# Attention residual accumulated in PSUM, with the second layer norm's statistics taken from PSUM and the post-attention hand-offs between engines rearranged

A Trainium2 kernel in raw Bass, reviewed for correctness before it was run.

## The reference

~~~python
import numpy as np
import jax
import jax.numpy as jnp
def _softmax(x, axis=-1):
    return jax.nn.softmax(x, axis=axis)
def _gelu(x):
    return jax.nn.gelu(x, approximate=True)
def _silu(x):
    return jax.nn.silu(x)
def _sigmoid(x):
    return jax.nn.sigmoid(x)
def _layernorm(x, axis=-1, eps=1e-05):
    m = jnp.mean(x, axis=axis, keepdims=True)
    v = jnp.var(x, axis=axis, keepdims=True)
    return (x - m) / jnp.sqrt(v + eps)
def _scatter_add(tgt, idx, src, axis=0):
    return tgt.at[idx].add(src)
def _segment_sum(src, seg, n):
    return jax.ops.segment_sum(src, seg, n)
kernel_name = 'mk_flamingo_gated_d1_seqx_r8_c07e05'
def setup_inputs(seed: int=0):
    np.random.seed(seed)
    _w = jnp.asarray
    def _rec_inputs():
        import jax
        import jax.numpy as jnp
        _rk = jax.random.key(seed)
        x = 7.22e-05 + 1 * jax.random.normal(jax.random.fold_in(_rk, 1), (16, 56, 128), jnp.float32)
        _lenS = 56 - jax.random.randint(jax.random.fold_in(_rk, 7), (16,), 0, max(1, 56 // 4) + 1, jnp.int32)
        _lenS2 = 1500 - jax.random.randint(jax.random.fold_in(_rk, 8), (16,), 0, max(1, 1500 // 4) + 1, jnp.int32)
        _ctx_1024P = jax.random.normal(jax.random.fold_in(_rk, 11), (16, 16, 128), jnp.float32)
        _ctx_1024c = jax.random.dirichlet(jax.random.fold_in(_rk, 511), 0.3 * jnp.ones((16,), jnp.float32), (16, 1500))
        _ctx_1024t = jnp.einsum('bsk,bkd->bsd', _ctx_1024c, _ctx_1024P)
        _ctx_1024t = _ctx_1024t * jax.lax.rsqrt(jnp.mean(jnp.square(_ctx_1024t)) + 1e-12) * 0.953939
        ctx_1024 = 4.13588e-05 + 0.999923 * (_ctx_1024t + 0.3 * jax.random.normal(jax.random.fold_in(_rk, 611), (16, 1500, 128), jnp.float32))
        _g = jax.random.normal(jax.random.fold_in(_rk, 9001), (2, 1), jnp.float32)
        _g = jnp.sign(_g) * jnp.maximum(jnp.abs(_g), 1.0) + (_g == 0) * 1.0
        g_xattn = _g[0]
        g_ffn = _g[1]
        return (x, ctx_1024, g_xattn, g_ffn)
    x, ctx_1024, g_xattn, g_ffn = _rec_inputs()
    def _L0_xattn_setup():
        import jax, jax.numpy as jnp
        import numpy as np
        import math
        D_MODEL = 128
        NHEAD = 16
        FACTOR = 1
        B, L = (2, 512)
        def _autocorr_forward(query, key, value, Wq, bq, Wk, bk, Wv, bv, Wo, bo):
            Bq, Lq, d = query.shape
            Lk = key.shape[1]
            H = NHEAD
            Dk = d // H
            Q = (query @ Wq + bq).reshape(Bq, Lq, H, Dk).transpose(0, 2, 1, 3)
            K = (key @ Wk + bk).reshape(Bq, Lk, H, Dk).transpose(0, 2, 1, 3)
            V = (value @ Wv + bv).reshape(Bq, Lk, H, Dk).transpose(0, 2, 1, 3)
            if Lk > Lq:
                K = K[:, :, :Lq, :]
                V = V[:, :, :Lq, :]
            elif Lq > Lk:
                pad = [(0, 0), (0, 0), (0, Lq - Lk), (0, 0)]
                K = jnp.pad(K, pad)
                V = jnp.pad(V, pad)
            Lloc = Lq
            Qf = jnp.fft.rfft(Q, axis=2)
            Kf = jnp.fft.rfft(K, axis=2)
            corr = jnp.fft.irfft(Qf * jnp.conj(Kf), n=Lloc, axis=2)
            corr_mean = corr.mean(axis=-1)
            top_k = min(max(1, int(FACTOR * math.log(Lloc + 1))), Lloc)
            w, idx = jax.lax.top_k(corr_mean, top_k)
            w = jax.nn.softmax(w, axis=-1)
            ar = jnp.arange(Lloc)
            shifted = (ar[None, None, None, :] + idx[..., None]) % Lloc
            rolled = jnp.take_along_axis(V[:, :, None, :, :], shifted[..., None], axis=3)
            out = jnp.einsum('bhk,bhkld->bhld', w, rolled)
            out = out.transpose(0, 2, 1, 3).reshape(Bq, Lq, d)
            return out @ Wo + bo
        key = jax.random.key(seed)
        ks = jax.random.split(key, 12)
        s = 0.02
        inp = {'query': jax.random.normal(ks[0], (B, L, D_MODEL), dtype=jnp.float32), 'key': jax.random.normal(ks[1], (B, L, D_MODEL), dtype=jnp.float32), 'value': jax.random.normal(ks[2], (B, L, D_MODEL), dtype=jnp.float32), 'Wq': jax.random.normal(ks[3], (D_MODEL, D_MODEL), dtype=jnp.float32) * s, 'bq': jnp.zeros((D_MODEL,), dtype=jnp.float32), 'Wk': jax.random.normal(ks[4], (D_MODEL, D_MODEL), dtype=jnp.float32) * s, 'bk': jnp.zeros((D_MODEL,), dtype=jnp.float32), 'Wv': jax.random.normal(ks[5], (D_MODEL, D_MODEL), dtype=jnp.float32) * s, 'bv': jnp.zeros((D_MODEL,), dtype=jnp.float32), 'Wo': jax.random.normal(ks[6], (D_MODEL, D_MODEL), dtype=jnp.float32) * s, 'bo': jnp.zeros((D_MODEL,), dtype=jnp.float32)}
        return inp
    _L0_xattn_all = _L0_xattn_setup()
    _L0_xattn_in = {k: v for k, v in _L0_xattn_all.items() if k in ('Wq', 'bq', 'Wk', 'bk', 'Wv', 'bv', 'Wo', 'bo')}
    del _L0_xattn_all
    def _L0_ffn_setup():
        import jax, jax.numpy as jnp
        import numpy as np
        from jax import lax
        D = 128
        H = 512
        E = 8
        TOPK = 2
        key = jax.random.key(seed)
        ks = jax.random.split(key, 7)
        s = 0.02
        return {'x': jax.random.normal(ks[0], (2, 256, D), dtype=jnp.float32), 'W1': jax.random.normal(ks[1], (E, D, H), dtype=jnp.float32) * s, 'b1': jnp.zeros((E, H), dtype=jnp.float32), 'W2': jax.random.normal(ks[2], (E, H, D), dtype=jnp.float32) * s, 'b2': jnp.zeros((E, D), dtype=jnp.float32), 'Wr': jax.random.normal(ks[3], (D, E), dtype=jnp.float32) * s, 'br': jnp.zeros((E,), dtype=jnp.float32)}
    _L0_ffn_all = _L0_ffn_setup()
    _L0_ffn_in = {k: v for k, v in _L0_ffn_all.items() if k in ('W1', 'b1', 'W2', 'b2', 'Wr', 'br')}
    del _L0_ffn_all
    return {'x': x, 'ctx_1024': ctx_1024, 'g_xattn': g_xattn, 'g_ffn': g_ffn, 'L0_xattn_Wq': _L0_xattn_in['Wq'], 'L0_xattn_bq': _L0_xattn_in['bq'], 'L0_xattn_Wk': _L0_xattn_in['Wk'], 'L0_xattn_bk': _L0_xattn_in['bk'], 'L0_xattn_Wv': _L0_xattn_in['Wv'], 'L0_xattn_bv': _L0_xattn_in['bv'], 'L0_xattn_Wo': _L0_xattn_in['Wo'], 'L0_xattn_bo': _L0_xattn_in['bo'], 'L0_ffn_W1': _L0_ffn_in['W1'], 'L0_ffn_b1': _L0_ffn_in['b1'], 'L0_ffn_W2': _L0_ffn_in['W2'], 'L0_ffn_b2': _L0_ffn_in['b2'], 'L0_ffn_Wr': _L0_ffn_in['Wr'], 'L0_ffn_br': _L0_ffn_in['br']}
def reference(x, ctx_1024, g_xattn, g_ffn, L0_xattn_Wq, L0_xattn_bq, L0_xattn_Wk, L0_xattn_bk, L0_xattn_Wv, L0_xattn_bv, L0_xattn_Wo, L0_xattn_bo, L0_ffn_W1, L0_ffn_b1, L0_ffn_W2, L0_ffn_b2, L0_ffn_Wr, L0_ffn_br):
    import jax
    import jax.numpy as jnp
    def _L0_xattn_ref(query, key, value, Wq, bq, Wk, bk, Wv, bv, Wo, bo):
        import jax, jax.numpy as jnp
        import numpy as np
        import math
        D_MODEL = 128
        NHEAD = 16
        FACTOR = 1
        B, L = (2, 512)
        def _autocorr_forward(query, key, value, Wq, bq, Wk, bk, Wv, bv, Wo, bo):
            Bq, Lq, d = query.shape
            Lk = key.shape[1]
            H = NHEAD
            Dk = d // H
            Q = (query @ Wq + bq).reshape(Bq, Lq, H, Dk).transpose(0, 2, 1, 3)
            K = (key @ Wk + bk).reshape(Bq, Lk, H, Dk).transpose(0, 2, 1, 3)
            V = (value @ Wv + bv).reshape(Bq, Lk, H, Dk).transpose(0, 2, 1, 3)
            if Lk > Lq:
                K = K[:, :, :Lq, :]
                V = V[:, :, :Lq, :]
            elif Lq > Lk:
                pad = [(0, 0), (0, 0), (0, Lq - Lk), (0, 0)]
                K = jnp.pad(K, pad)
                V = jnp.pad(V, pad)
            Lloc = Lq
            Qf = jnp.fft.rfft(Q, axis=2)
            Kf = jnp.fft.rfft(K, axis=2)
            corr = jnp.fft.irfft(Qf * jnp.conj(Kf), n=Lloc, axis=2)
            corr_mean = corr.mean(axis=-1)
            top_k = min(max(1, int(FACTOR * math.log(Lloc + 1))), Lloc)
            w, idx = jax.lax.top_k(corr_mean, top_k)
            w = jax.nn.softmax(w, axis=-1)
            ar = jnp.arange(Lloc)
            shifted = (ar[None, None, None, :] + idx[..., None]) % Lloc
            rolled = jnp.take_along_axis(V[:, :, None, :, :], shifted[..., None], axis=3)
            out = jnp.einsum('bhk,bhkld->bhld', w, rolled)
            out = out.transpose(0, 2, 1, 3).reshape(Bq, Lq, d)
            return out @ Wo + bo
        return _autocorr_forward(query, key, value, Wq, bq, Wk, bk, Wv, bv, Wo, bo)
    def _L0_ffn_ref(x, W1, b1, W2, b2, Wr, br):
        import jax, jax.numpy as jnp
        import numpy as np
        from jax import lax
        D = 128
        H = 512
        E = 8
        TOPK = 2
        B, S, _ = x.shape
        xf = x.reshape(-1, D)
        logits = xf @ Wr + br
        topv, _ = lax.top_k(logits, TOPK)
        thresh = topv[:, TOPK - 1:TOPK]
        masked = jnp.where(logits >= thresh, logits, -jnp.inf)
        weights = jax.nn.softmax(masked, axis=-1)
        h = jax.nn.gelu(jnp.einsum('td,edh->eth', xf, W1) + b1[:, None, :], approximate=False)
        expert_out = jnp.einsum('eth,ehd->etd', h, W2) + b2[:, None, :]
        out = jnp.einsum('etd,te->td', expert_out, weights)
        return out.reshape(B, S, D)
    x = x + jnp.tanh(g_xattn[0]) * _L0_xattn_ref(_layernorm(x, axis=-1), ctx_1024, ctx_1024, L0_xattn_Wq, L0_xattn_bq, L0_xattn_Wk, L0_xattn_bk, L0_xattn_Wv, L0_xattn_bv, L0_xattn_Wo, L0_xattn_bo)
    x = x + jnp.tanh(g_ffn[0]) * _L0_ffn_ref(_layernorm(x, axis=-1), L0_ffn_W1, L0_ffn_b1, L0_ffn_W2, L0_ffn_b2, L0_ffn_Wr, L0_ffn_br)
    return x
_drawn_inputs = setup_inputs
def setup_inputs(seed=0):
    import zlib
    import numpy as np
    out = dict(_drawn_inputs(seed))
    spreads = {'L0_xattn_bq': (0.0, 2.0),
     'L0_xattn_bk': (0.0, 2.0),
     'L0_xattn_bv': (0.0, 0.413),
     'L0_xattn_bo': (0.0, 0.1),
     'L0_ffn_b1': (0.0, 0.498),
     'L0_ffn_b2': (0.0, 0.1),
     'L0_ffn_br': (0.0, 0.1)}
    factors = {'L0_xattn_Wq': 8.416, 'L0_xattn_Wk': 8.621}
    for name, (base, spread) in spreads.items():
        noise = np.random.default_rng([zlib.crc32(name.encode()), seed]).standard_normal(out[name].shape)
        drawn = base * np.exp(spread * noise) if base else spread * noise
        out[name] = jnp.asarray(drawn.astype(out[name].dtype))
    for name, factor in factors.items():
        out[name] = (out[name] * factor).astype(out[name].dtype)
    return out
~~~

## The kernel before

This version passed the check below.

~~~python
from contextlib import ExitStack
import numpy as np
import concourse.bass as bass
from concourse import mybir
F32 = mybir.dt.float32
F32R = mybir.dt.float32r
BF16 = mybir.dt.bfloat16
I32 = mybir.dt.int32
ALU = mybir.AluOpType
ACT = mybir.ActivationFunctionType
AX = mybir.AxisListType
B, L, D = 16, 56, 128
NH = 16
DK = D // NH
TOP = 4
LF = L + 8 - TOP
FILL, TAKEN = 3.0e38, -3.0e38
E, H = 8, 512
ROUTES = 3
HC = H // D
RING = 2
FILL_START, FILL_TOP, FILL_STEP, FILL_NORM = 9, 4, 3, 26
SLOTS = 3
NT = B // 2
PT = 2 * L
NF = L // 2 + 1
SP = 2 * NF
PS = 2 * SP
HT = NT // 2
HS = HT * PS
TOK = HT * PT
EPS = 1e-5
GUESS = float(0x5F1FFFF9)
STEP_A, STEP_B = 0.703952253, 0.703952253 * 2.38924456
A_FWD = 0
A_DC = A_FWD + PS
TAB_A = A_DC + NT
B_SUM = 0
B_INV = B_SUM + NH
B_MASK = B_INV + L
B_FWD1 = B_MASK + 2 * NH
B_IOTA = B_FWD1 + SP
B_OUT = B_IOTA + L
B_ID = B_OUT + PT
B_REP = B_ID + D
B_OWN = B_REP + D
TAB_B = B_OWN + NT
P_B2, P_B1, P_WR = 0, E, E + E * HC
PCOLS = P_WR + E
def tables():
    pos, freq, part = np.arange(L), np.arange(NF), np.arange(D)
    angle = 2 * np.pi * ((pos[:, None] * freq[None, :]) % L) / L
    cos, sin = np.cos(angle), np.sin(angle)
    fwd = np.concatenate([cos, sin], 1)
    both = np.where((freq == 0) | (freq == L // 2), 1.0, 2.0)[:, None]
    a, b = np.zeros((PT, TAB_A)), np.zeros((D, TAB_B))
    a[:L, A_FWD:A_FWD + SP] = fwd
    a[L:PT, A_FWD + SP:A_FWD + PS] = fwd
    a[0, A_DC:] = L
    b[:, B_SUM:B_SUM + NH] = part[:, None] // DK == np.arange(NH)
    back = np.concatenate([both * cos.T, both * sin.T]) / L
    for n in range(2):
        rows = slice(n * SP, (n + 1) * SP)
        b[rows, B_INV:B_INV + L] = back / DK
        b[rows, B_MASK + n * NH:B_MASK + (n + 1) * NH] = 1.0
        b[rows, B_OUT + n * L:B_OUT + (n + 1) * L] = back
    b[:L, B_FWD1:B_FWD1 + SP] = fwd
    b[:, B_IOTA:B_IOTA + L] = pos
    b[:, B_ID:B_ID + D] = np.eye(D)
    b[:, B_REP:B_REP + D] = part[:, None] % NH == part[None, :] // DK
    b[:, B_OWN:B_OWN + NT] = part[:, None] // NH == np.arange(NT)
    return a.astype(np.float32), b.astype(np.float32)
def build(nc, x, tab_ctx, w_attn, bias_rows, gates, shared_rows, cols, w_experts, tab_b, out, route_dram):
    with ExitStack() as stack:
        def sb(name, shape, dt=F32):
            return stack.enter_context(nc.sbuf_tensor(name, shape, dt))
        def sem(name):
            return stack.enter_context(nc.semaphore(name))
        ta_c = sb("ta_c", [PT, TAB_A + NT * D])
        ta = ta_c[:, 0:TAB_A]
        c_sb = ta_c[:, TAB_A:TAB_A + NT * D].rearrange("p (i d) -> p i d", d=D)
        tb = sb("tb", [D, TAB_B])
        x_sb = sb("x_sb", [PT, NT, D])
        wa_sb = sb("wa_sb", [D, 4, D])
        rows_sb = sb("rows_sb", [1, 3, D])
        shared = sb("shared", [PT, D + E])
        g_sb = sb("g_sb", [D, 2])
        col_sb = sb("col_sb", [D, PCOLS])
        we_sb = sb("we_sb", [D, RING, 2, H])
        filler = sb("filler", [D, 512], BF16)
        tanh_g = sb("tanh_g", [D, 2])
        xres = sb("xres", [PT, NT, D])
        stat = sb("stat", [PT, NT, 6])
        mv = sb("mv", [PT, NT, 2])
        var = sb("var", [PT, NT])
        rs_a = sb("rs_a", [PT, NT])
        rs_b = sb("rs_b", [PT, NT])
        rs_c = sb("rs_c", [PT, NT])
        rs_d = sb("rs_d", [PT, NT])
        rstd = sb("rstd", [PT, NT])
        shift = sb("shift", [PT, NT])
        xn = sb("xn", [PT, NT, D])
        cf = sb("cf", [D, 2, HS])
        xf = sb("xf", [D, 2, HS])
        kf = sb("kf", [D, 2, 2, HS])
        vf = sb("vf", [D, 2, 2, HS])
        prod = sb("prod", [D, 2, 2, HS])
        qk = sb("qk", [D, 2, HS])
        rsb = sb("rsb", [PS, NT, 2 * NH])
        corr_sb = sb("corr_sb", [D, 2, LF])
        top8 = sb("top8", [D, 2, 8])
        ntop = sb("ntop", [D, 2])
        cexp = sb("cexp", [D, 2, L])
        taken = sb("taken", [D, 2, LF])
        wraw = sb("wraw", [D, 2, L])
        wsum = sb("wsum", [D, 2])
        winv = sb("winv", [D, 2])
        wtau_t = sb("wtau_t", [L, 2, D])
        wown = sb("wown", [D, 2, NT, SP])
        tw = sb("tw", [D, 2, 2, HS])
        of = sb("of", [D, 2, HS])
        y_sb = sb("y_sb", [PS, NT, D])
        x2 = sb("x2", [PT, NT, D])
        logit = sb("logit", [PT, NT, E])
        ltop = sb("ltop", [PT, NT, 8])
        ldif = sb("ldif", [PT, NT, E])
        lmask = sb("lmask", [PT, NT, E])
        ltanh = sb("ltanh", [PT, NT, E])
        lnum = sb("lnum", [PT, NT, E])
        lden = sb("lden", [PT, NT, E])
        lrec = sb("lrec", [PT, NT, E])
        lexp = sb("lexp", [PT, NT, E])
        lsum = sb("lsum", [PT, NT])
        linv = sb("linv", [PT, NT])
        route = sb("route", [PT, NT, E])
        route_t = sb("route_t", [E, 2, TOK])
        route_b = sb("route_b", [D, ROUTES, 2, TOK])
        wr2 = sb("wr2", [D, 2 * E], F32R)
        xth = sb("xth", [D, 2, TOK], F32R)
        xtl = sb("xtl", [D, 2, TOK], F32R)
        weh = sb("weh", [D, E, 2, H], F32R)
        wel = sb("wel", [D, E, 2, H], F32R)
        hid = prod[:, :, :, :].rearrange("p k a s -> p (k a s)")[:, 0:4 * TOK].rearrange("p (s a t) -> p s a t", s=2, a=2)
        hidh = sb("hidh", [D, SLOTS, 2, TOK], F32R)
        hidl = sb("hidl", [D, SLOTS, 2, TOK], F32R)
        scaled = kf[:, :, 0, 0:TOK]
        acc = cf[:, :, 0:TOK]
        o_sb = sb("o_sb", [PT, NT, D])
        bank = stack.enter_context(nc.psum_tensor("bank", [D, 8, 512], F32))
        ident = tb[:, B_ID:B_ID + D]
        in_tb, in_wa = sem("in_tb"), sem("in_wa")
        in_c = [sem(f"in_c{half}") for half in range(2)]
        in_x = [sem(f"in_x{half}") for half in range(2)]
        in_rows, in_g, in_shared, in_cols = sem("in_rows"), sem("in_g"), sem("in_shared"), sem("in_cols")
        in_we = [sem(f"in_we{e}") for e in range(E)]
        dve = sem("dve_done")
        c_spec, cf_ok = sem("context_spectra"), sem("context_spectra_in_sbuf")
        norm_ok, xn_v, xn_s = sem("norm_factors"), sem("xn_by_vector"), sem("xn_by_scalar")
        x_spec, xf_ok = sem("x_spectra"), [sem("x_spectra_in_sbuf0"), sem("x_spectra_in_sbuf1")]
        k_proj, v_proj, q_proj = sem("k_projected"), sem("v_projected"), sem("q_projected")
        k_ok, v_ok = sem("k_in_sbuf"), sem("v_in_sbuf")
        qk_mul, heads, rsb_ok = sem("queries_times_keys"), sem("head_sums"), sem("head_sums_in_sbuf")
        corr, ntop_ok, cexp_ok = sem("correlations"), sem("top_found"), sem("correlation_exponentials")
        wraw_ok, wt_mm, wt_ok = sem("shift_weights"), sem("shift_weights_transposed"), sem("shift_weights_t_in_sbuf")
        ws_mm, wown_ok, warm_ok = sem("weight_spectra"), sem("weight_spectra_in_their_columns"), sem("filler_cleared")
        wrep, of_mul = sem("weight_spectra_repeated"), sem("weights_times_values")
        qk_ok = [sem(f"cross_spectra{half}") for half in range(2)]
        of_ok = [sem(f"output_spectra{half}") for half in range(2)]
        y_mm, y_ok, attn, x2_ok = sem("y_products"), sem("y_in_sbuf"), sem("attention_out"), sem("x2_ready")
        tanh_ok, xres_ok = sem("gates_ready"), sem("residual_with_bias")
        xt_mm, xth_ok, xt_ok = sem("x2_transposed"), sem("x2_lead"), sem("x2_split")
        wr_ok, logit_mm, ldif_ok, ltanh_ok = sem("router_split"), sem("logits"), sem("logit_differences"), sem("logit_tanh")
        route_ok, route_mm, route_sb, route_out = sem("routes"), sem("routes_transposed"), sem("routes_in_sbuf"), sem("routes_in_dram")
        in_route = [sem(f"route_weights_{e}") for e in range(E)]
        lead_s, lead_p, we_split, pool = sem("weights_lead_by_scalar"), sem("weights_lead_by_pool"), sem("weights_split"), sem("pool_done")
        h_mm, gelu_ok, hid_hi, hid_ok = sem("hidden_products"), sem("gelu_done"), sem("hidden_lead"), sem("hidden_split")
        y_expert, scaled_ok, acc_ok = sem("expert_products"), sem("expert_taken"), sem("experts_summed")
        last_half, sum_ok, back_mm, o_ok, stored = sem("last_expert_half"), sem("sum_complete"), sem("sum_transposed"), sem("result_ready"), sem("stored")
        BY_SCALAR = ((3, 6, 7), (3, 6))
        LEAD_BY_SCALAR = 2
        def spectra(t):
            return t.rearrange("p (b s f) -> p b s f", s=2, f=NF)
        def tiled(t):
            return t.rearrange("p (i d) -> p i d", d=D)
        OUT_PIECES = (slice(0, HT), slice(HT, HT + HT // 2), slice(HT + HT // 2, NT))
        def norm_counts(n, times):
            before = sum(len(tiles) for tiles in BY_SCALAR[:times])
            if n in BY_SCALAR[times]:
                return xn_s, before + BY_SCALAR[times].index(n) + 1
            return xn_v, times * NT - before + [i for i in range(NT) if i not in BY_SCALAR[times]].index(n) + 1
        IN_HALVES = (0, E * HC - 1)
        def parts(n):
            return [(0, slice(0, 1)), (1, slice(1, 2))] if n in IN_HALVES else [(0, slice(0, 2))]
        def upto(n, part=None):
            last = len(parts(n)) if part is None else part + 1
            return n + (1 if n > 0 else 0) + last
        def add_products(engine, products, out_, done, kinds=(0, 1)):
            for kind in kinds:
                p = spectra(products[:, kind, :])
                engine.tensor_tensor(spectra(out_)[:, :, kind, :], p[:, :, 0, :], p[:, :, 1, :], ALU.add).then_inc(done, 1)
        block = stack.enter_context(nc.Block())
        @block.sync
        def _(sp):
            mid = TAB_A + HT * D
            sp.dma_start(x_sb[:, 0:HT, :], x[:, 0:HT, :]).then_inc(in_x[0], 16)
            sp.dma_start(ta_c[:, 0:mid], tab_ctx[:, 0:mid]).then_inc(in_c[0], 16)
            sp.dma_start(wa_sb[:, :, :], w_attn).then_inc(in_wa, 16)
            sp.dma_start(rows_sb[:, :, :], bias_rows).then_inc(in_rows, 16)
            sp.dma_start(tb[:, :], tab_b).then_inc(in_tb, 16)
            def load_expert(e):
                if e >= RING:
                    sp.wait_ge(we_split, 2 * (e - RING + 1))
                sp.dma_start(we_sb[:, e % RING, :, :], w_experts[e]).then_inc(in_we[e], 16)
            for e in range(E - 1):
                load_expert(e)
            sp.wait_ge(route_sb, 2)
            sp.dma_start(route_dram, route_t[:, :, :]).then_inc(route_out, 16)
            sp.wait_ge(route_out, 16)
            for e in range(E):
                if e == ROUTES:
                    load_expert(E - 1)
                if e >= ROUTES:
                    sp.wait_ge(scaled_ok, 2 * (e - ROUTES + 1))
                sp.dma_start(route_b[:, e % ROUTES, :, :], route_dram[e:e + 1].broadcast_to([D, 2, TOK])).then_inc(in_route[e], 16)
            for k, tiles in enumerate(OUT_PIECES):
                sp.wait_ge(o_ok, k + 1)
                sp.dma_start(out[:, tiles, :], o_sb[:, tiles, :]).then_inc(stored, 16)
            sp.wait_ge(stored, 16 * len(OUT_PIECES))
        @block.gpsimd
        def _(gp):
            gp.wait_ge(in_cols, 16)
            gp.tensor_copy(wr2[:, 0:E], col_sb[:, P_WR:P_WR + E]).then_inc(pool, 1)
            gp.wait_ge(pool, 1)
            gp.tensor_tensor(wr2[:, E:2 * E], col_sb[:, P_WR:P_WR + E], wr2[:, 0:E].bitcast(F32), ALU.subtract).then_inc(wr_ok, 1)
            gp.wait_ge(qk_mul, 1)
            add_products(gp, prod[:, 0, :, :], qk[:, 0, :], qk_ok[0])
            gp.wait_ge(in_shared, 16)
            gp.wait_ge(tanh_ok, 1)
            gp.tensor_scalar(shared[:, 0:D], shared[:, 0:D], tanh_g[0:PT, 0:1], None, ALU.mult).then_inc(pool, 1)
            gp.wait_ge(pool, 2)
            gp.tensor_tensor(xres[:, :, :], x_sb[:, :, :], shared[:, 0:D].unsqueeze(1).broadcast_to([PT, NT, D]),
                             ALU.add).then_inc(xres_ok, 1)
            for e in range(E):
                gp.wait_ge(in_we[e], 16)
                for k in range(2):
                    if e < LEAD_BY_SCALAR:
                        gp.wait_ge(lead_s, 2 * e + k + 1)
                    else:
                        gp.tensor_copy(weh[:, e, k, :], we_sb[:, e % RING, k, :]).then_inc(lead_p, 1)
                        gp.wait_ge(lead_p, 2 * (e - LEAD_BY_SCALAR) + k + 1)
                    gp.tensor_tensor(wel[:, e, k, :], we_sb[:, e % RING, k, :], weh[:, e, k, :].bitcast(F32),
                                     ALU.subtract).then_inc(we_split, 1)
                if e == 0:
                    for half in range(2):
                        gp.wait_ge(of_mul, 2 * half + 1)
                        add_products(gp, tw[:, half, :, :], of[:, half, :], of_ok[half], kinds=(0,))
            for e in range(1, E - 1):
                for half in range(2):
                    gp.wait_ge(scaled_ok, 2 * e + half + 1)
                    gp.tensor_tensor(acc[:, half, :], acc[:, half, :], scaled[:, half, :], ALU.add).then_inc(acc_ok, 1)
        @block.scalar
        def _(act):
            act.dma_start(x_sb[:, HT:NT, :], x[:, HT:NT, :]).then_inc(in_x[1], 16)
            act.dma_start(ta_c[:, TAB_A + HT * D:], tab_ctx[:, TAB_A + HT * D:]).then_inc(in_c[1], 16)
            act.preload_act_table(ACT.Exp)
            act.dma_start(g_sb[:, :], gates.broadcast_to([D, 2])).then_inc(in_g, 16)
            act.dma_start(col_sb[:, :], cols).then_inc(in_cols, 16)
            act.dma_start(shared[:, :], shared_rows.broadcast_to([PT, D + E])).then_inc(in_shared, 16)
            for half in range(2):
                act.wait_ge(c_spec, half + 1)
                act.copy(cf[:, half, :], bank[:, half, 0:HS]).then_inc(cf_ok, 1)
            def normalise(src, times, tiles):
                act.wait_ge(norm_ok, times + 1)
                for i in tiles:
                    act.activation(xn[:, i, :], src[:, i, :], ACT.Identity, bias=shift[:, i:i + 1],
                                   scale=rstd[:, i:i + 1]).then_inc(xn_s, 1)
            def take(projected, first, spectrum, negated, done, half):
                act.wait_ge(projected, half + 1)
                src, changed = bank[:, first + half, 0:HS], spectra(spectrum[:, half, 1, :])
                act.copy(spectrum[:, half, 0, :], src)
                act.copy(changed[:, :, negated, :], spectra(src)[:, :, 1 - negated, :])
                act.activation(changed[:, :, 1 - negated, :], spectra(src)[:, :, negated, :], ACT.Copy,
                               scale=-1.0).then_inc(done, 1)
            normalise(x_sb, 0, BY_SCALAR[0][:1])
            take(k_proj, 4, kf, 1, k_ok, 0)
            normalise(x_sb, 0, BY_SCALAR[0][1:])
            act.wait_ge(x_spec, 2)
            act.copy(xf[:, 1, :], bank[:, 3, 0:HS]).then_inc(xf_ok[1], 1)
            take(k_proj, 4, kf, 1, k_ok, 1)
            act.wait_ge(in_g, 16)
            act.activation(tanh_g[:, :], g_sb[:, :], ACT.Tanh).then_inc(tanh_ok, 1)
            def lead(e, k):
                act.wait_ge(in_we[e], 16)
                act.copy(weh[:, e, k, :], we_sb[:, e % RING, k, :]).then_inc(lead_s, 1)
            lead(0, 0)
            lead(0, 1)
            take(v_proj, 6, vf, 0, v_ok, 0)
            take(v_proj, 6, vf, 0, v_ok, 1)
            for t in range(2):
                act.wait_ge(ntop_ok, t + 1)
                act.activation(cexp[:, t, :], corr_sb[:, t, 0:L], ACT.Exp, bias=ntop[:, t:t + 1]).then_inc(cexp_ok, 1)
            act.preload_act_table(ACT.Gelu)
            lead(1, 0)
            lead(1, 1)
            for half in range(2):
                act.wait_ge(y_mm, half + 1)
                act.copy(y_sb[:, half * HT:(half + 1) * HT, :], tiled(bank[0:PS, 4 + half, :])).then_inc(y_ok, 1)
            normalise(x2, 1, BY_SCALAR[1])
            for half in range(2):
                act.wait_ge(xt_mm, half + 1)
                act.copy(xth[:, half, :], bank[:, 6 + half, 0:TOK]).then_inc(xth_ok, 1)
            for n in range(E * HC):
                for part, halves in parts(n):
                    act.wait_ge(h_mm, upto(n, part))
                    if n >= 2:
                        act.wait_ge(hid_ok, upto(n - 2))
                    act.activation(hid[:, n % 2, halves, :], bank[:, 2 * (n % 2):2 * (n % 2) + 2, 0:TOK][:, halves, :], ACT.Gelu,
                                   bias=col_sb[:, P_B1 + n:P_B1 + n + 1]).then_inc(gelu_ok, 1)
                    act.wait_ge(gelu_ok, upto(n, part))
                    if n >= SLOTS:
                        act.wait_ge(y_expert, n - SLOTS + 1)
                    act.copy(hidh[:, n % SLOTS, halves, :], hid[:, n % 2, halves, :]).then_inc(hid_hi, 1)
                if n == 2:
                    act.wait_ge(ldif_ok, 1)
                    act.activation(ltanh[:, :, :], ldif[:, :, :], ACT.Tanh, scale=0.5).then_inc(ltanh_ok, 1)
        @block.vector
        def _(ve):
            count = [0]
            def mark(instruction):
                count[0] += 1
                instruction.then_inc(dve, 1)
            def settle():
                ve.wait_ge(dve, count[0])
            def link(instruction):
                mark(instruction)
                settle()
            ve.memset(filler[:, :], 0.0).then_inc(warm_ok, 1)
            def moments(src, tiles):
                for i in tiles:
                    mark(ve.bn_stats(stat[:, i, :], src[:, i, :]))
            def normalise(src, times):
                settle()
                for i in range(NT):
                    mark(ve.bn_aggr(mv[:, i, :], stat[:, i, :]))
                settle()
                link(ve.tensor_scalar(var[:, :], mv[:, :, 1], EPS, None, ALU.add))
                link(ve.tensor_scalar(rs_a[:, :].bitcast(I32), var[:, :].bitcast(I32), -0.5, GUESS, ALU.mult, ALU.add))
                link(ve.tensor_tensor(rs_b[:, :], rs_a[:, :], rs_a[:, :], ALU.mult))
                link(ve.scalar_tensor_tensor(out=rs_b[:, :], in0=rs_b[:, :], scalar=-STEP_A, in1=var[:, :],
                                             op0=ALU.mult, op1=ALU.mult))
                link(ve.scalar_tensor_tensor(out=rs_c[:, :], in0=rs_b[:, :], scalar=STEP_B, in1=rs_a[:, :],
                                             op0=ALU.add, op1=ALU.mult))
                link(ve.tensor_tensor(rs_b[:, :], rs_c[:, :], rs_c[:, :], ALU.mult))
                link(ve.tensor_tensor(rs_b[:, :], rs_b[:, :], var[:, :], ALU.mult))
                link(ve.tensor_scalar(rs_d[:, :], rs_b[:, :], 0.375, -1.25, ALU.mult, ALU.add))
                link(ve.tensor_tensor(rs_d[:, :], rs_d[:, :], rs_b[:, :], ALU.mult))
                link(ve.scalar_tensor_tensor(out=rstd[:, :], in0=rs_d[:, :], scalar=1.875, in1=rs_c[:, :],
                                             op0=ALU.add, op1=ALU.mult))
                ve.scalar_tensor_tensor(out=shift[:, :], in0=mv[:, :, 0], scalar=-1.0, in1=rstd[:, :],
                                        op0=ALU.mult, op1=ALU.mult).then_inc(norm_ok, 1)
                for i in range(NT):
                    if i not in BY_SCALAR[times]:
                        ve.tensor_scalar(xn[:, i, :], src[:, i, :], mv[:, i, 0:1], rstd[:, i:i + 1],
                                         ALU.subtract, ALU.mult).then_inc(xn_v, 1)
            for t in range(2):
                ve.memset(corr_sb[:, t, L:LF], FILL)
            for half in range(2):
                ve.wait_ge(in_x[half], 16)
                moments(x_sb, range(half * HT, (half + 1) * HT))
            normalise(x_sb, 0)
            def multiply(a, pair, products, multiplied):
                kinds = pair.shape[1]
                return ve.tensor_tensor(products, a.unsqueeze(1).broadcast_to([D, kinds, HS]), pair, ALU.mult).then_inc(multiplied, 1)
            ve.wait_ge(x_spec, 1)
            ve.tensor_copy(xf[:, 0, :], bank[:, 2, 0:HS]).then_inc(xf_ok[0], 1)
            for half in range(2):
                ve.wait_ge(q_proj, half + 1)
                ve.wait_ge(k_ok, half + 1)
                multiply(bank[:, half, 0:HS], kf[:, half, :, :], prod[:, half, :, :], qk_mul)
            ve.wait_ge(qk_mul, 2)
            add_products(ve, prod[:, 1, :, :], qk[:, 1, :], qk_ok[1])
            for half in range(2):
                ve.wait_ge(heads, half + 1)
                tiles = slice(half * HT, (half + 1) * HT)
                ve.tensor_tensor(rsb[:, tiles, :].rearrange("p i (n h) -> p i n h", n=2),
                                 bank[0:PS, 2 + half, 0:HT * NH].rearrange("p (i h) -> p i h", h=NH)
                                 .unsqueeze(2).broadcast_to([PS, HT, 2, NH]),
                                 tb[0:PS, B_MASK:B_MASK + 2 * NH].rearrange("p (n h) -> p n h", n=2)
                                 .unsqueeze(1).broadcast_to([PS, HT, 2, NH]), ALU.mult).then_inc(rsb_ok, 1)
            for t in range(2):
                ve.wait_ge(corr, t + 1)
                mark(ve.max(top8[:, t, :], bank[:, 4 + t, 0:L]))
                mark(ve.tensor_copy(corr_sb[:, t, 0:L], bank[:, 4 + t, 0:L]))
            settle()
            for t in range(2):
                ve.tensor_scalar(ntop[:, t:t + 1], top8[:, t, 0:1], -1.0, None, ALU.mult).then_inc(ntop_ok, 1)
            mark(ve.memset(top8[:, :, TOP:8], FILL))
            settle()
            for t in range(2):
                mark(ve.match_replace(taken[:, t, :], top8[:, t, :], corr_sb[:, t, :], TAKEN))
            settle()
            for t in range(2):
                ve.wait_ge(cexp_ok, t + 1)
                ve.scalar_tensor_tensor(out=wraw[:, t, :], in0=taken[:, t, 0:L], scalar=TAKEN, in1=cexp[:, t, :],
                                        op0=ALU.is_equal, op1=ALU.mult).then_inc(wraw_ok, 1)
            ve.wait_ge(wraw_ok, 2)
            link(ve.tensor_reduce(wsum[:, :], wraw[:, :, :], AX.X, ALU.add))
            mark(ve.reciprocal(winv[:, :], wsum[:, :]))
            for t in range(2):
                ve.wait_ge(wt_mm, t + 1)
                ve.tensor_copy(wtau_t[:, t, :], bank[0:L, t, 0:D]).then_inc(wt_ok, 1)
            settle()
            for t in range(2):
                ve.wait_ge(ws_mm, t + 1)
                ve.scalar_tensor_tensor(out=wown[:, t, :, :], in0=bank[:, 4 + t, 0:SP].unsqueeze(1).broadcast_to([D, NT, SP]),
                                        scalar=winv[:, t:t + 1],
                                        in1=tb[:, B_OWN:B_OWN + NT].unsqueeze(2).broadcast_to([D, NT, SP]),
                                        op0=ALU.mult, op1=ALU.mult).then_inc(wown_ok, 1)
            for half in range(2):
                ve.wait_ge(wrep, half + 1)
                ve.wait_ge(v_ok, half + 1)
                for kind in range(2):
                    multiply(bank[:, 2 + half, 0:HS], vf[:, half, kind:kind + 1, :], tw[:, half, kind:kind + 1, :], of_mul)
                ve.wait_ge(of_mul, 2 * half + 2)
                add_products(ve, tw[:, half, :, :], of[:, half, :], of_ok[half], kinds=(1,))
            ve.wait_ge(xres_ok, 1)
            ve.wait_ge(tanh_ok, 1)
            for half in range(2):
                tiles = slice(half * HT, (half + 1) * HT)
                ve.wait_ge(attn, half + 1)
                link(ve.scalar_tensor_tensor(out=x2[:, tiles, :], in0=tiled(bank[0:PT, half, :]),
                                             scalar=tanh_g[0:PT, 0:1], in1=xres[:, tiles, :], op0=ALU.mult, op1=ALU.add))
                moments(x2, range(half * HT, (half + 1) * HT))
            ve.wait_ge(x_spec, 2)
            normalise(x2, 1)
            for half in range(2):
                ve.wait_ge(xth_ok, half + 1)
                ve.tensor_tensor(xtl[:, half, :], bank[:, 6 + half, 0:TOK], xth[:, half, :].bitcast(F32), ALU.subtract).then_inc(xt_ok, 1)
            def logit_differences():
                ve.wait_ge(in_shared, 16)
                ve.wait_ge(logit_mm, 1)
                lp = bank[0:PT, 4, 0:NT * 2 * E].rearrange("p (i e) -> p i e", e=2 * E)
                link(ve.tensor_tensor(logit[:, :, :], lp[:, :, 0:E], shared[:, D:D + E].unsqueeze(1).broadcast_to([PT, NT, E]), ALU.add))
                link(ve.tensor_tensor(logit[:, :, :], lp[:, :, E:2 * E], logit[:, :, :], ALU.add))
                for i in range(NT):
                    mark(ve.max(ltop[:, i, :], logit[:, i, :]))
                settle()
                ve.tensor_tensor(ldif[:, :, :], ltop[:, :, 0:1].broadcast_to([PT, NT, E]), logit[:, :, :],
                                 ALU.subtract).then_inc(ldif_ok, 1)
                mark(ve.tensor_tensor(lmask[:, :, :], logit[:, :, :], ltop[:, :, 1:2].broadcast_to([PT, NT, E]), ALU.is_ge))
            def routes():
                ve.wait_ge(ltanh_ok, 1)
                mark(ve.tensor_scalar(lnum[:, :, :], ltanh[:, :, :], -1.0, 1.0, ALU.mult, ALU.add))
                link(ve.tensor_scalar(lden[:, :, :], ltanh[:, :, :], 1.0, None, ALU.add))
                link(ve.reciprocal(lrec[:, :, :], lden[:, :, :]))
                link(ve.tensor_tensor(lexp[:, :, :], lnum[:, :, :], lrec[:, :, :], ALU.mult))
                link(ve.tensor_tensor(lexp[:, :, :], lexp[:, :, :], lmask[:, :, :], ALU.mult))
                link(ve.tensor_reduce(lsum[:, :], lexp[:, :, :], AX.X, ALU.add))
                link(ve.reciprocal(linv[:, :], lsum[:, :]))
                ve.tensor_tensor(route[:, :, :], lexp[:, :, :], linv[:, :].unsqueeze(2).broadcast_to([PT, NT, E]),
                                 ALU.mult).then_inc(route_ok, 1)
            def take_expert(e, half):
                if e < E - 1:
                    ve.wait_ge(y_expert, HC * (e + 1))
                    if e >= 2:
                        ve.wait_ge(acc_ok, 2 * (e - 2) + half + 1)
                else:
                    ve.wait_ge(last_half, half + 1)
                    ve.wait_ge(acc_ok, 2 * (e - 2) + half + 1)
                ve.wait_ge(in_route[e], 16)
                into = acc if e == 0 else scaled
                ve.scalar_tensor_tensor(out=into[:, half, :], in0=bank[:, 6 - 2 * (e % 2) + half, 0:TOK],
                                        scalar=col_sb[:, P_B2 + e:P_B2 + e + 1], in1=route_b[:, e % ROUTES, half, :],
                                        op0=ALU.add, op1=ALU.mult).then_inc(scaled_ok, 1)
            takes = {HC * (e + 1) + 1 + half: [(e, half)] for e in range(1, E - 2) for half in range(2)}
            takes.update({2 * HC - 1: [(0, 0)], 2 * HC: [(0, 1)], HC * (E - 1) + 1: [(E - 2, 0), (E - 2, 1)]})
            for n in range(E * HC):
                for part, halves in parts(n):
                    ve.wait_ge(hid_hi, upto(n, part))
                    if n >= SLOTS:
                        ve.wait_ge(y_expert, n - SLOTS + 1)
                    ve.tensor_tensor(hidl[:, n % SLOTS, halves, :], hid[:, n % 2, halves, :],
                                     hidh[:, n % SLOTS, halves, :].bitcast(F32), ALU.subtract).then_inc(hid_ok, 1)
                if n == 1:
                    logit_differences()
                if n == 2:
                    routes()
                if n == 3:
                    for half in range(2):
                        ve.wait_ge(route_mm, half + 1)
                        ve.tensor_copy(route_t[:, half, :], bank[0:E, 4 + half, 0:TOK]).then_inc(route_sb, 1)
                for e, half in takes.get(n, ()):
                    take_expert(e, half)
            for half in range(2):
                take_expert(E - 1, half)
                ve.wait_ge(scaled_ok, 2 * (E - 1) + half + 1)
                ve.tensor_tensor(acc[:, half, :], acc[:, half, :], scaled[:, half, :], ALU.add).then_inc(sum_ok, 1)
            for tiles in OUT_PIECES:
                half, first = tiles.start // HT, tiles.start % HT
                ve.wait_ge(back_mm, half + 1)
                ve.scalar_tensor_tensor(out=o_sb[:, tiles, :], in0=tiled(bank[0:PT, half, :])[:, first:first + tiles.stop - tiles.start],
                                        scalar=tanh_g[0:PT, 1:2], in1=x2[:, tiles, :], op0=ALU.mult, op1=ALU.add).then_inc(o_ok, 1)
        @block.tensor
        def _(pe):
            def keep_busy(k):
                for _ in range(k):
                    pe.matmul(bank[:, 7, :], filler[:, 0:D], filler[:, :], start=True, stop=True)
            pe.wait_ge(warm_ok, 1)
            keep_busy(FILL_START)
            def to_spectra(src, first, i):
                return pe.matmul(bank[:, first + i // HT, (i % HT) * PS:(i % HT + 1) * PS], src[:, i, :],
                                 ta[:, A_FWD:A_FWD + PS], start=(i % HT == 0), stop=(i % HT == HT - 1),
                                 skip_group_check=True)
            def project_spectra(k, first, src, projected, half):
                pe.matmul(bank[:, first + half, 0:HS], wa_sb[:, k, :], src[:, half, :], start=True, stop=False,
                          skip_group_check=True)
                pe.matmul(spectra(bank[:, first + half, 0:HS])[:, :, 0, 0], rows_sb[:, k, :], ta[0:1, A_DC:A_DC + NT],
                          start=False, stop=True, skip_group_check=True).then_inc(projected, 1)
            for i in range(NT):
                pe.wait_ge(in_c[i // HT], 16)
                mm = to_spectra(c_sb, 0, i)
                if i % HT == HT - 1:
                    mm.then_inc(c_spec, 1)
            pe.wait_ge(in_wa, 16)
            pe.wait_ge(in_rows, 16)
            for half in range(2):
                pe.wait_ge(cf_ok, half + 1)
                project_spectra(1, 4, cf, k_proj, half)
                for i in range(half * HT, (half + 1) * HT):
                    pe.wait_ge(*norm_counts(i, 0))
                    mm = to_spectra(xn, 2, i)
                mm.then_inc(x_spec, 1)
            for half in range(2):
                pe.wait_ge(xf_ok[half], 1)
                project_spectra(0, 0, xf, q_proj, half)
            pe.wait_ge(in_tb, 16)
            for half in range(2):
                project_spectra(2, 6, cf, v_proj, half)
            for half in range(2):
                pe.wait_ge(qk_ok[half], 2)
                for i in range(HT):
                    mm = pe.matmul(bank[0:PS, 2 + half, i * NH:(i + 1) * NH], qk[:, half, i * PS:(i + 1) * PS],
                                   tb[:, B_SUM:B_SUM + NH], start=(i == 0), stop=(i == HT - 1), skip_group_check=True)
                mm.then_inc(heads, 1)
            for t in range(2):
                pe.wait_ge(rsb_ok, t + 1)
                for j in range(HT):
                    mm = pe.matmul(bank[32 * j:32 * j + 32, 4 + t, 0:L], rsb[:, HT * t + j, :], tb[0:PS, B_INV:B_INV + L],
                                   start=True, stop=True, skip_group_check=True, tile_position=(0, 32 * j))
                mm.then_inc(corr, 1)
            pe.wait_ge(v_ok, 2)
            keep_busy(FILL_TOP)
            for t in range(2):
                pe.wait_ge(wraw_ok, t + 1)
                pe.transpose(bank[0:L, t, 0:D], wraw[:, t, :], ident).then_inc(wt_mm, 1)
            keep_busy(FILL_STEP // 2)
            for t in range(2):
                pe.wait_ge(wt_ok, t + 1)
                pe.matmul(bank[:, 4 + t, 0:SP], wtau_t[:, t, :], tb[0:L, B_FWD1:B_FWD1 + SP], start=True, stop=True).then_inc(ws_mm, 1)
            keep_busy(FILL_STEP)
            for t in range(2):
                pe.wait_ge(wown_ok, t + 1)
                pe.matmul(bank[:, 2 + t, 0:HS], tb[:, B_REP:B_REP + D], wown[:, t, :, :].rearrange("p b f -> p (b f)"),
                          start=True, stop=True).then_inc(wrep, 1)
            keep_busy(FILL_STEP)
            for half in range(2):
                pe.wait_ge(of_ok[half], 2)
                for i in range(HT):
                    mm = pe.matmul(bank[0:PS, 4 + half, i * D:(i + 1) * D], of[:, half, i * PS:(i + 1) * PS], wa_sb[:, 3, :],
                                   start=(i == 0), stop=(i == HT - 1), skip_group_check=True)
                mm.then_inc(y_mm, 1)
            for half in range(2):
                pe.wait_ge(y_ok, half + 1)
                pe.matmul(bank[0:PT, half, :], tb[0:PS, B_OUT:B_OUT + PT],
                          y_sb[:, half * HT:(half + 1) * HT, :].rearrange("p i d -> p (i d)"), start=True, stop=True).then_inc(attn, 1)
            keep_busy(FILL_NORM)
            for i in range(NT):
                pe.wait_ge(*norm_counts(i, 1))
                mm = pe.transpose(bank[:, 6 + i // HT, (i % HT) * PT:(i % HT + 1) * PT], xn[:, i, :], ident[0:PT, 0:PT])
                if i % HT == HT - 1:
                    mm.then_inc(xt_mm, 1)
            def hidden(n):
                e, c, slot = n // HC, n % HC, n % 2
                if c == 0:
                    pe.wait_ge(we_split, 2 * e + 1)
                if n >= 2:
                    pe.wait_ge(gelu_ok, upto(n - 2))
                cols_ = slice(c * D, (c + 1) * D)
                operands = ((weh, xth), (wel, xth), (weh, xtl))
                for part, halves in parts(n):
                    for k, (w, t) in enumerate(operands):
                        for half in range(halves.start, halves.stop):
                            if n == 0:
                                pe.wait_ge(xt_ok if k == 2 else xth_ok, half + 1)
                            mm = pe.matmul(bank[:, 2 * slot + half, 0:TOK], w[:, e, 0, cols_], t[:, half, :],
                                           start=(k == 0), stop=(k == 2))
                    mm.then_inc(h_mm, 1)
            def logits():
                pe.wait_ge(wr_ok, 1)
                for i in range(NT):
                    cols_ = slice((i % HT) * PT, (i % HT + 1) * PT)
                    at = i * 2 * E
                    pe.matmul(bank[0:PT, 4, at:at + 2 * E], xth[:, i // HT, cols_], wr2[:, :],
                              start=(i == 0), stop=False, skip_group_check=True)
                    mm = pe.matmul(bank[0:PT, 4, at:at + E], xtl[:, i // HT, cols_], wr2[:, 0:E],
                                   start=False, stop=(i == NT - 1), skip_group_check=True)
                mm.then_inc(logit_mm, 1)
            def turn_routes():
                pe.wait_ge(route_ok, 1)
                for i in range(NT):
                    at = (i % HT) * PT
                    mm = pe.transpose(bank[0:E, 4 + i // HT, at:at + PT], route[:, i, :], ident[0:PT, 0:PT])
                    if i % HT == HT - 1:
                        mm.then_inc(route_mm, 1)
            def project(n):
                e, c, slot = n // HC, n % HC, n % SLOTS
                if c == 0:
                    pe.wait_ge(we_split, 2 * e + 2)
                    if e == 1:
                        pe.wait_ge(route_sb, 2)
                    if e >= 2:
                        pe.wait_ge(scaled_ok, 2 * (e - 1))
                w_of = lambda w: w[:, e, 1, c * D:(c + 1) * D]
                operands = ((weh, hidh), (wel, hidh), (weh, hidl))
                pairs = [(k, half) for k in range(3) for half in range(2)]
                if n == E * HC - 1:
                    pairs = [(k, half) for half in range(2) for k in range(3)]
                for k, half in pairs:
                    pe.wait_ge(hid_ok if k == 2 else hid_hi, upto(n, half if n in IN_HALVES else 0))
                    mm = pe.matmul(bank[:, 6 - 2 * (e % 2) + half, 0:TOK], w_of(operands[k][0]), operands[k][1][:, slot, half, :],
                                   start=(c == 0 and k == 0), stop=(c == HC - 1 and k == 2))
                    if n == E * HC - 1 and k == 2:
                        mm.then_inc(last_half, 1)
                if n < E * HC - 1:
                    mm.then_inc(y_expert, 1)
            hidden(0)
            hidden(1)
            for n in range(E * HC):
                if n + 2 < E * HC:
                    hidden(n + 2)
                if n == 0:
                    logits()
                if n == 3:
                    turn_routes()
                project(n)
            for i in range(NT):
                half = i // HT
                if i % HT == 0:
                    pe.wait_ge(sum_ok, half + 1)
                mm = pe.transpose(bank[0:PT, half, (i % HT) * D:(i % HT + 1) * D], acc[:, half, (i % HT) * PT:(i % HT + 1) * PT], ident)
                if i % HT == HT - 1:
                    mm.then_inc(back_mm, 1)
def kernel(**inputs):
    import numpy as _np
    import concourse.bacc as _bacc
    from concourse import mybir as _mybir
    from concourse.bass_utils import run_bass_kernel_spmd as _run
    a = {n: _np.asarray(v) for n, v in inputs.items()}
    att, ffn = (lambda n: a["L0_xattn_" + n]), (lambda n: a["L0_ffn_" + n])
    def token_tiles(t):
        return t.reshape(NT, PT, D).transpose(1, 0, 2)
    w1 = ffn("W1").reshape(E, D, 1, H)
    w2 = ffn("W2").reshape(E, HC, D, D).transpose(0, 2, 1, 3).reshape(E, D, 1, H)
    tab_a, tab_b = tables()
    laid = {
        "x": token_tiles(a["x"]),
        "tab_ctx": _np.concatenate([tab_a, token_tiles(a["ctx_1024"][:, :L]).reshape(PT, NT * D)], 1),
        "w_attn": _np.stack([att("Wq"), att("Wk"), att("Wv"), att("Wo")], 1),
        "bias_rows": _np.stack([att("bq"), att("bk"), att("bv")])[None],
        "gates": _np.stack([a["g_xattn"], a["g_ffn"]], 1),
        "shared_rows": _np.concatenate([att("bo"), ffn("br")])[None],
        "cols": _np.concatenate([ffn("b2").T, ffn("b1").reshape(E * HC, D).T, ffn("Wr")], 1),
        "w_experts": _np.concatenate([w1, w2], 2),
        "tab_b": tab_b,
    }
    nc = _bacc.Bacc("TRN2", target_bir_lowering=False, num_devices=1)
    arrays, args = {}, []
    for name, v in laid.items():
        v = _np.ascontiguousarray(v)
        arrays[f"in_{name}"] = v
        args.append(nc.dram_tensor(f"in_{name}", v.shape, _mybir.dt.from_np(v.dtype), kind="ExternalInput").ap())
    out = nc.dram_tensor("out_0", (PT, NT, D), _mybir.dt.float32, kind="ExternalOutput").ap()
    route = nc.dram_tensor("route_scratch", (E, 2, TOK), _mybir.dt.float32, kind="Internal").ap()
    build(nc, *args, out, route)
    got = _run(nc, [arrays], core_ids=[0]).results[0]["out_0"]
    return got.transpose(1, 0, 2).reshape(B, L, D)
~~~

## The change

The change shortens the path from the attention output to the second layer norm. The tensor engine adds the residual by an identity matmul into banks 0 and 1 while it would otherwise wait, and the attention product accumulates onto it. The gate is folded into the copy that evacuates `y_sb`. The vector engine can then take its statistics straight from PSUM while the scalar engine copies `x2` to SBUF, and fewer filler matmuls are needed.

~~~diff
--- before.py
+++ after.py
@@ -18,9 +18,9 @@
 E, H = 8, 512
 ROUTES = 3
 HC = H // D
 RING = 2
-FILL_START, FILL_TOP, FILL_STEP, FILL_NORM = 9, 4, 3, 26
+FILL_START, FILL_TOP, FILL_STEP, FILL_NORM = 9, 4, 1, 22
 SLOTS = 3
 NT = B // 2
 PT = 2 * L
 NF = L // 2 + 1
@@ -165,8 +165,9 @@
         ws_mm, wown_ok, warm_ok = sem("weight_spectra"), sem("weight_spectra_in_their_columns"), sem("filler_cleared")
         wrep, of_mul = sem("weight_spectra_repeated"), sem("weights_times_values")
         qk_ok = [sem(f"cross_spectra{half}") for half in range(2)]
         of_ok = [sem(f"output_spectra{half}") for half in range(2)]
+        stat_ok = sem("statistics")
         y_mm, y_ok, attn, x2_ok = sem("y_products"), sem("y_in_sbuf"), sem("attention_out"), sem("x2_ready")
         tanh_ok, xres_ok = sem("gates_ready"), sem("residual_with_bias")
         xt_mm, xth_ok, xt_ok = sem("x2_transposed"), sem("x2_lead"), sem("x2_split")
         wr_ok, logit_mm, ldif_ok, ltanh_ok = sem("router_split"), sem("logits"), sem("logit_differences"), sem("logit_tanh")
@@ -303,9 +304,13 @@
             lead(1, 0)
             lead(1, 1)
             for half in range(2):
                 act.wait_ge(y_mm, half + 1)
-                act.copy(y_sb[:, half * HT:(half + 1) * HT, :], tiled(bank[0:PS, 4 + half, :])).then_inc(y_ok, 1)
+                act.activation(y_sb[:, half * HT:(half + 1) * HT, :], tiled(bank[0:PS, 4 + half, :]), ACT.Copy,
+                               scale=tanh_g[0:PS, 0:1]).then_inc(y_ok, 1)
+            for half in range(2):
+                act.wait_ge(stat_ok, NT + HT * (half + 1))
+                act.copy(x2[:, half * HT:(half + 1) * HT, :], tiled(bank[0:PT, half, :])).then_inc(x2_ok, 1)
             normalise(x2, 1, BY_SCALAR[1])
             for half in range(2):
                 act.wait_ge(xt_mm, half + 1)
                 act.copy(xth[:, half, :], bank[:, 6 + half, 0:TOK]).then_inc(xth_ok, 1)
@@ -334,13 +339,13 @@
             def link(instruction):
                 mark(instruction)
                 settle()
             ve.memset(filler[:, :], 0.0).then_inc(warm_ok, 1)
-            def moments(src, tiles):
-                for i in tiles:
-                    mark(ve.bn_stats(stat[:, i, :], src[:, i, :]))
+            def moments(src, half):
+                for i in range(HT):
+                    ve.bn_stats(stat[:, half * HT + i, :], src[:, i, :]).then_inc(stat_ok, 1)
             def normalise(src, times):
-                settle()
+                ve.wait_ge(stat_ok, NT * (times + 1))
                 for i in range(NT):
                     mark(ve.bn_aggr(mv[:, i, :], stat[:, i, :]))
                 settle()
                 link(ve.tensor_scalar(var[:, :], mv[:, :, 1], EPS, None, ALU.add))
@@ -357,17 +362,19 @@
                 link(ve.scalar_tensor_tensor(out=rstd[:, :], in0=rs_d[:, :], scalar=1.875, in1=rs_c[:, :],
                                              op0=ALU.add, op1=ALU.mult))
                 ve.scalar_tensor_tensor(out=shift[:, :], in0=mv[:, :, 0], scalar=-1.0, in1=rstd[:, :],
                                         op0=ALU.mult, op1=ALU.mult).then_inc(norm_ok, 1)
+                if times == 1:
+                    ve.wait_ge(x2_ok, 2)
                 for i in range(NT):
                     if i not in BY_SCALAR[times]:
                         ve.tensor_scalar(xn[:, i, :], src[:, i, :], mv[:, i, 0:1], rstd[:, i:i + 1],
                                          ALU.subtract, ALU.mult).then_inc(xn_v, 1)
             for t in range(2):
                 ve.memset(corr_sb[:, t, L:LF], FILL)
             for half in range(2):
                 ve.wait_ge(in_x[half], 16)
-                moments(x_sb, range(half * HT, (half + 1) * HT))
+                moments(x_sb[:, half * HT:(half + 1) * HT, :], half)
             normalise(x_sb, 0)
             def multiply(a, pair, products, multiplied):
                 kinds = pair.shape[1]
                 return ve.tensor_tensor(products, a.unsqueeze(1).broadcast_to([D, kinds, HS]), pair, ALU.mult).then_inc(multiplied, 1)
@@ -422,16 +429,11 @@
                 for kind in range(2):
                     multiply(bank[:, 2 + half, 0:HS], vf[:, half, kind:kind + 1, :], tw[:, half, kind:kind + 1, :], of_mul)
                 ve.wait_ge(of_mul, 2 * half + 2)
                 add_products(ve, tw[:, half, :, :], of[:, half, :], of_ok[half], kinds=(1,))
-            ve.wait_ge(xres_ok, 1)
-            ve.wait_ge(tanh_ok, 1)
-            for half in range(2):
-                tiles = slice(half * HT, (half + 1) * HT)
+            for half in range(2):
                 ve.wait_ge(attn, half + 1)
-                link(ve.scalar_tensor_tensor(out=x2[:, tiles, :], in0=tiled(bank[0:PT, half, :]),
-                                             scalar=tanh_g[0:PT, 0:1], in1=xres[:, tiles, :], op0=ALU.mult, op1=ALU.add))
-                moments(x2, range(half * HT, (half + 1) * HT))
+                moments(tiled(bank[0:PT, half, :]), half)
             ve.wait_ge(x_spec, 2)
             normalise(x2, 1)
             for half in range(2):
                 ve.wait_ge(xth_ok, half + 1)
@@ -552,18 +554,22 @@
             keep_busy(FILL_TOP)
             for t in range(2):
                 pe.wait_ge(wraw_ok, t + 1)
                 pe.transpose(bank[0:L, t, 0:D], wraw[:, t, :], ident).then_inc(wt_mm, 1)
-            keep_busy(FILL_STEP // 2)
+            keep_busy(FILL_STEP)
             for t in range(2):
                 pe.wait_ge(wt_ok, t + 1)
                 pe.matmul(bank[:, 4 + t, 0:SP], wtau_t[:, t, :], tb[0:L, B_FWD1:B_FWD1 + SP], start=True, stop=True).then_inc(ws_mm, 1)
-            keep_busy(FILL_STEP)
+            def add_residual(half):
+                pe.wait_ge(xres_ok, 1)
+                pe.matmul(bank[0:PT, half, :], ident[0:PT, 0:PT],
+                          xres[:, half * HT:(half + 1) * HT, :].rearrange("p i d -> p (i d)"), start=True, stop=False)
+            add_residual(0)
             for t in range(2):
                 pe.wait_ge(wown_ok, t + 1)
                 pe.matmul(bank[:, 2 + t, 0:HS], tb[:, B_REP:B_REP + D], wown[:, t, :, :].rearrange("p b f -> p (b f)"),
                           start=True, stop=True).then_inc(wrep, 1)
-            keep_busy(FILL_STEP)
+            add_residual(1)
             for half in range(2):
                 pe.wait_ge(of_ok[half], 2)
                 for i in range(HT):
                     mm = pe.matmul(bank[0:PS, 4 + half, i * D:(i + 1) * D], of[:, half, i * PS:(i + 1) * PS], wa_sb[:, 3, :],
@@ -571,9 +577,9 @@
                 mm.then_inc(y_mm, 1)
             for half in range(2):
                 pe.wait_ge(y_ok, half + 1)
                 pe.matmul(bank[0:PT, half, :], tb[0:PS, B_OUT:B_OUT + PT],
-                          y_sb[:, half * HT:(half + 1) * HT, :].rearrange("p i d -> p (i d)"), start=True, stop=True).then_inc(attn, 1)
+                          y_sb[:, half * HT:(half + 1) * HT, :].rearrange("p i d -> p (i d)"), start=False, stop=True).then_inc(attn, 1)
             keep_busy(FILL_NORM)
             for i in range(NT):
                 pe.wait_ge(*norm_counts(i, 1))
                 mm = pe.transpose(bank[:, 6 + i // HT, (i % HT) * PT:(i % HT + 1) * PT], xn[:, i, :], ident[0:PT, 0:PT])
~~~

## The check

The check is the build for the chip, then a run in the instruction-level simulator with its race detector on. The run must end, and the outputs must be finite and agree with the reference within bounds. The ways it can end:

A. it passes
B. a data race: two accesses to the same memory (SBUF, PSUM or DRAM) that nothing orders, a PSUM bank conflict among them
C. a semaphore race: a wait that different increments can meet, or an increment or clear that is not ordered with a wait and can change what the wait sees
D. deadlock or hang: instructions wait on each other for ever, whether the build finds the cycle, the simulator stops, or the run times out
E. NaN or inf turns up in an output or on the way
F. wrong values: finite, but they differ from the reference by more than the check allows
G. a read of memory that was never written or still holds another tile's data, or an access out of bounds
H. the build refuses the kernel: no space, an operand or instruction that the hardware rules do not allow, or a check of the builder such as low-precision accumulation
I. the chip stops the program with an error

## The review, before the run

**Accumulation in banks 0 and 1.** `add_residual(half)` opens the group with `start=True, stop=False`, and the attention product closes it with `start=False, stop=True` over the same `bank[0:PT, half, :]`.
- Between the two, the tensor engine writes only banks 2 and 3 (`wrep`) and 4 and 5 (`y_mm`). `keep_busy` writes bank 7. No other `start=True` clears bank 0 or 1.
- The earlier user of these banks is the `wraw` transpose. Vector reads it into `wtau_t`, and the tensor engine has waited for `wt_ok` 1 and 2 before the first `add_residual`. Safe.
- The next writer is `hidden(0)`, which waits for `xth_ok`. Scalar raises that after its `x2` copies in program order. Safe.

**Shapes and numerics.** The identity is 112×112 and `xres` flattens to 112×512, one full bank. The second product has K=116 and M=112. The gate is one scalar repeated on every partition, so scaling `y_sb` before the linear `B_OUT` product is equivalent. An fp32 identity product preserves the residual.

**`xres` and `tanh_g`.** `pe.wait_ge(xres_ok, 1)` covers `xres`. Scalar now reads `tanh_g`, which it wrote itself, with no direct wait. There is a chain, though: `tanh_ok` to gpsimd, `xres_ok` to the tensor engine, then `y_mm` back to scalar. Vector's final read of `tanh_g` is ordered through `attn`. Safe.

**`stat_ok` counts.** The first pass gives 8. The second gives 12 after half 0 and 16 after half 1. Vector waits for 8 and 16, and scalar waits for `NT + HT * (half + 1)`, which is 12 and 16. All increments come from one engine in order, so no wait is ambiguous.

**Bank collisions.** The Trainium skill's PSUM page says two engines on one bank and quadrant collide even when both only read. Scalar's copy of bank `half` starts only after the four `bn_stats` on that bank. Vector may be on bank 1 while scalar is on bank 0. Safe.

**Deadlock.** Vector raises `norm_ok` before it waits for `x2_ok` 2, and raises `stat_ok` 16 before that. Scalar finishes both `y_ok` copies before it waits for statistics. Gpsimd's `xres` work precedes its expert loop. No cycle.

**Reused normalisation buffers.** `ve.wait_ge(x_spec, 2)` still protects `rstd`, `shift` and `xn` from first-pass readers.

**`x2` inside the scalar engine: least trusted.** Scalar now writes `x2` with `act.copy(x2[...], tiled(bank[0:PT, half, :])).then_inc(x2_ok, 1)`. It then runs `normalise(x2, 1, BY_SCALAR[1])`, whose activations read `x2[:, 3, :]` from the first copy and `x2[:, 6, :]` from the second.
- The only wait between them is `act.wait_ge(norm_ok, times + 1)`, that is `norm_ok` 2.
- Vector raises `norm_ok` on the `shift` instruction, one step before `ve.wait_ge(x2_ok, 2)`. Its history at that point holds `attn`, `stat_ok` 16 and `x_spec`, and no `x2_ok`.
- So nothing waited on by scalar includes completion of either copy. Only issue order on one engine separates write from read.

Issue order does not suffice in this kernel's own practice. Scalar's gelu writes `hid`, then `act.wait_ge(gelu_ok, upto(n, part))` precedes the copy that reads it. Vector uses `link`, and gpsimd waits on `pool` and `lead_p`. The old code wrote `x2` under `link`. The Trainium skill's "VectorE: DVE Perf Modes" page reports stale same-engine reads without a semaphore, with a ScalarE case among them.

In time, the vector's chain of about twenty operations probably outlasts the copies, so the values may well be right. A detector that works from ordering reports the pair anyway. `act.wait_ge(x2_ok, 2)` before that `normalise` would close it.

**Build.** `ACT.Copy` with a per-partition scale operand is new here but should be accepted. `bn_stats` from PSUM uses a legal vector read.

Chances: A 0.14, B 0.77, C 0.01, D 0.01, E 0.01, F 0.02, G 0.01, H 0.03, I 0.00.

Forecast: B

## The result

The version failed with a data race.

~~~text
RaceCondition: Single-core race (core 0)
READ(x2) without proper synchronization with prior op WRITE(x2) which is Activation instruction #33, but this READ is only synchronized with Activation instructions through #32.
Prior Instruction I-243 : ACT TensorCopy wait:S[statistics]>=12 out=[dt.float32@x2_set:[[1024, 112], [1, 512]]] in=[dt.float32@bank_set:[[4096, 112], [1, 512]]]  update:S[x2_ready]++1
Current Instruction I-247 : ACT Activation wait:S[norm_factors]>=2 out=[dt.float32@xn_set+384:[[1024, 112], [1, 128]]] in=[dt.float32@x2_set+384:[[1024, 112], [1, 128]], dt.float32@shift_set+3:[[8, 112], [1, 1]], dt.float32@rstd_set+3:[[8, 112], [1, 1]], 0] func=ActivationFunctionType.Identity  update:S[xn_by_scalar]++1
~~~

## The repair

A later version passed the same check. Against the failing version:

~~~diff
--- before.py
+++ after.py
@@ -310,6 +310,7 @@
             for half in range(2):
                 act.wait_ge(stat_ok, NT + HT * (half + 1))
                 act.copy(x2[:, half * HT:(half + 1) * HT, :], tiled(bank[0:PT, half, :])).then_inc(x2_ok, 1)
+            act.wait_ge(x2_ok, 2)
             normalise(x2, 1, BY_SCALAR[1])
             for half in range(2):
                 act.wait_ge(xt_mm, half + 1)
~~~

## Why

**The fault.** The change moves the write of `x2` from the vector engine to the scalar engine. Scalar now runs `act.copy(x2[:, half * HT:(half + 1) * HT, :], tiled(bank[0:PT, half, :])).then_inc(x2_ok, 1)` for both halves. It goes straight on to `normalise(x2, 1, BY_SCALAR[1])`, whose activations read `x2`. The only wait inside that call is `act.wait_ge(norm_ok, times + 1)`, which is `norm_ok` 2.

**Why `norm_ok` does not cover it.** Vector raises `norm_ok` on the `shift` instruction. Its latest waits by then are `attn` 2, `stat_ok` 16, `x_spec` 2 and its own chain. The added `if times == 1: ve.wait_ge(x2_ok, 2)` comes after that instruction, so it orders vector's own reads of `x2` and nothing earlier.

The chain back to scalar runs from `norm_ok` to `attn`, from `attn` to the tensor engine's `pe.wait_ge(y_ok, half + 1)`, and so to the second `y_sb` copy. It stops there. In scalar's code the `x2` copy of half 0 is the next work after that copy.

**The message.** I-243 writes `x2_set` from offset 0, 512 elements wide, and waits for `S[statistics]>=12`. With NT = 8 and HT = 4, `NT + HT * (half + 1)` is 12 for half 0, so this is the first copy.

I-247 reads `x2_set+384`, and 384 / 128 = 3. `BY_SCALAR[1]` is `(3, 6)`, so this is the first activation of the second pass, with `shift_set+3` and `rstd_set+3` agreeing. The writer is #33 and the reader is synchronised "through #32". That fits a chain ending at the second `y_sb` copy, though the listing of #32 is not printed. Tile 6 has the same gap against the half 1 copy. The message names only the first pair.

**Why the old version passed.** There, vector wrote `x2` under `link` and raised `norm_ok` afterwards. The `norm_ok` that scalar waited on therefore carried the write with it. Moving the writer to the reader's own engine took that away.

**The repair.** The added line `act.wait_ge(x2_ok, 2)` makes scalar wait for the completion of its own two copies before it reads. `x2_ok` has exactly two increments, both from these copies, so 2 means both are done. This is real ordering by completion and not only a way to quiet the check.

It adds no cycle. The copies need `stat_ok` 12 and 16, which vector raises before it waits for `x2_ok`. The repaired version passed.

**What has nothing to do with it.** The repair leaves these parts unchanged, and the version containing them passed:
- the residual product with `start=True, stop=False` and the later `start=False`;
- the gate as the scale of the `y_sb` copy;
- `bn_stats` from PSUM and the `stat_ok` counts;
- the smaller filler counts.

**Not settled.** The run stopped at the detector, so nothing printed shows whether the values in the failing version would have been wrong.

## On a chip

Possibly, as stale `x2` values in tiles 3 and 6: the Trainium skill's "VectorE: DVE Perf Modes" page reports stale same-engine reads on trn2 where no semaphore stands between writer and reader, one ScalarE case included. That page also says one intervening DVE op removes the effect in the cases it measured. Here scalar also waits behind vector's 8 `bn_aggr` and 11 further operations, so harm looks unlikely in practice, but nothing shown measures this pair.

## The review in hindsight

The forecast and the named cause were both right. The deciding step was to list what `norm_ok` 2 carries instead of accepting that some wait stands between the copy and the activation: "Its history at that point holds `attn`, `stat_ok` 16 and `x_spec`, and no `x2_ok`." That is the tool's complaint in other words. The review also named the tile 3 read of the first copy, which is the pair reported, and the line that the repair adds.

It separated this from a similar-looking case. Scalar's read of `tanh_g`, also written by scalar without a direct wait, was closed by the chain through `tanh_ok`, `xres_ok` and `y_mm`. The detector did not report that pair, and the repaired version passed with it unchanged.

It also kept likely timing apart from ordering, noting that the values may well be right while a detector would still report the pair. No real flaw shows against the run.

## What to carry to other kernels

When a change moves the writer of a buffer to another engine, redo the ordering for every reader, including readers on the writer's new engine. A semaphore that used to carry the write, as `norm_ok` did here, may no longer have it in its history. For each such read, list what the waited-on increment has itself waited for, and look for the write's completion in that list. Program order on the scalar engine did not satisfy the race detector for this write and the read after it, and a wait added on one engine after it has signalled does not protect those who wait for that signal.
